# A change to a kernel

A Trainium2 kernel in raw Bass. Each change is traced through the code before it is run; then its result is given, and at the end why.

## The inputs

From the reference program:

~~~python
kernel_name = 'mk_seq_postln_d1_jaxref_r4_864b27'
_drawn_inputs = setup_inputs
def setup_inputs(seed: int=0):
    np.random.seed(seed)
    _w = jnp.asarray
    def _L0_attn_setup():
        import jax, jax.numpy as jnp
        import numpy as np
        B, L, DM = (4, 512, 256)
        key = jax.random.key(seed)
        ks = jax.random.split(key, 13)
        n = lambda k, shape, s=1.0: jax.random.normal(k, shape, dtype=jnp.float32) * s
        W_SCALE = 0.02
        K_SCALE = 0.02
        return {'u': n(ks[0], (B, L, DM)), 'Wq': n(ks[1], (DM, DM), W_SCALE), 'bq': n(ks[2], (DM,), W_SCALE), 'Wk': n(ks[3], (DM, DM), W_SCALE), 'bk': n(ks[4], (DM,), W_SCALE), 'Wv': n(ks[5], (DM, DM), W_SCALE), 'bv': n(ks[6], (DM,), W_SCALE), 'k_kernel': n(ks[7], (DM, L), K_SCALE), 'k_D': n(ks[8], (DM,)), 'ssm_kernel': n(ks[9], (DM, L), K_SCALE), 'D': n(ks[10], (DM,)), 'Wo': n(ks[11], (DM, DM), W_SCALE), 'bo': n(ks[12], (DM,), W_SCALE)}
    _L0_attn_in = _L0_attn_setup()
    def _L0_ffn_setup():
        import jax, jax.numpy as jnp
        import numpy as np
        import math
        BETA = 0.9
        THRESHOLD = 1.0
        NUM_STEPS = 5
        ALPHA = 2.0
        @jax.custom_vjp
        def spike_fn(u):
            return (u > 0).astype(u.dtype)
        def _spike_fwd(u):
            return (spike_fn(u), u)
        def _spike_bwd(u, g):
            s = jnp.pi / 2.0 * ALPHA * u
            return (g * (ALPHA / 2.0) / (1.0 + s * s),)
        spike_fn.defvjp(_spike_fwd, _spike_bwd)
        key = jax.random.key(seed)
        k1, k2, k3 = jax.random.split(key, 3)
        n_embd = 256
        x = jax.random.normal(k1, (4, 512, n_embd), dtype=jnp.float32)
        W_fc = jax.random.normal(k2, (4 * n_embd, n_embd), dtype=jnp.float32) / math.sqrt(n_embd)
        W_proj = jax.random.normal(k3, (n_embd, 4 * n_embd), dtype=jnp.float32) / math.sqrt(4 * n_embd)
        return {'x': x, 'W_fc': W_fc, 'W_proj': W_proj}
    _L0_ffn_in = _L0_ffn_setup()
    _d = {'L0_attn_u': _L0_attn_in['u'], 'L0_attn_Wq': _L0_attn_in['Wq'], 'L0_attn_bq': _L0_attn_in['bq'], 'L0_attn_Wk': _L0_attn_in['Wk'], 'L0_attn_bk': _L0_attn_in['bk'], 'L0_attn_Wv': _L0_attn_in['Wv'], 'L0_attn_bv': _L0_attn_in['bv'], 'L0_attn_k_kernel': _L0_attn_in['k_kernel'], 'L0_attn_k_D': _L0_attn_in['k_D'], 'L0_attn_ssm_kernel': _L0_attn_in['ssm_kernel'], 'L0_attn_D': _L0_attn_in['D'], 'L0_attn_Wo': _L0_attn_in['Wo'], 'L0_attn_bo': _L0_attn_in['bo'], 'L0_ffn_W_fc': _L0_ffn_in['W_fc'], 'L0_ffn_W_proj': _L0_ffn_in['W_proj']}
    _x0 = _d['L0_attn_u']
    _d['L0_attn_u'] = jax.random.normal(jax.random.fold_in(jax.random.key(seed), 1), (16, 512, 256), dtype=_x0.dtype)
    del _x0
    return _d
def setup_inputs(seed=0):
    import zlib
    import numpy as np
    out = dict(_drawn_inputs(seed))
    spreads = {}
    factors = {'L0_attn_bq': 8.0,
     'L0_attn_bk': 8.0,
     'L0_attn_bv': 8.0,
     'L0_attn_k_kernel': 5.25,
     'L0_attn_k_D': 2.704,
     'L0_attn_ssm_kernel': 5.227}
    for name, (base, spread) in spreads.items():
        noise = np.random.default_rng([zlib.crc32(name.encode()), seed]).standard_normal(out[name].shape)
        drawn = base * np.exp(spread * noise) if base else spread * noise
        out[name] = jnp.asarray(drawn.astype(out[name].dtype))
    for name, factor in factors.items():
        out[name] = (out[name] * factor).astype(out[name].dtype)
    return out
~~~

## The kernel

This version passes the check below. Parts that the changes do not touch are left out, as marked.

~~~python
from contextlib import ExitStack
import concourse.bass as bass
from concourse import mybir
ALU = mybir.AluOpType
ACT = mybir.ActivationFunctionType
F32 = mybir.dt.float32
F16 = mybir.dt.float16
BF16 = mybir.dt.bfloat16
I32 = mybir.dt.int32
AX = mybir.AxisListType
P = 128
B, L, D, F = 16, 512, 256, 1024
NI = L // P
DT = D // P
FT = F // P
TOK = B * L
COL = NI * B
CH = 32
NC = D // CH
G = 8
GPC = CH // G
NG = D // G
HG = G // 2
HP = P // 2
QP = P // 4
ROWS = P + D * 2 * L
NCOPY = 16
# ... lines 28 to 30 left out
NU = 8
UP = TOK // NU
BOTH = 4
PIECES = 2
# ... lines 35 to 60 left out
def build(nc, uT, u, wcat, wk_n, wv_n, bias, bo, k1, k2, kd1, kd2, woT, wfT, wpT, out):
    theta = spike_thresholds()
    STAIRS = 2 * len(theta)
    w16_dram = nc.dram_tensor("w16_dram", [P, NC, 2, DT * 3 * CH], F16, kind="Internal").ap()
    ksplit_dram = nc.dram_tensor("ksplit_dram", [2, D * 2 * L], F16, kind="Internal").ap()
    kpad_dram = nc.dram_tensor("kpad_dram", [2, NCOPY, ROWS], F16, kind="Internal").ap()
    with ExitStack() as ctx:
        def sb(name, shape, dt):
            return ctx.enter_context(nc.sbuf_tensor(name, shape, dt))
        def sem(name):
            return ctx.enter_context(nc.semaphore(name))
# ... lines 72 to 76 left out
        u_maxima = sb("u_maxima", [P, NU + 2], F32)
# ... lines 78 to 91 left out
        arena = sb("arena", [P, 628 * KB // 4], F32)
# ... lines 93 to 99 left out
        u16 = part(64, F16, "p (a t n) -> p a t n", a=2, t=DT)
# ... lines 101 to 106 left out
        causal = part(0.25, F16)
        zeros = part(0.25, F16)
        bias_b = part(3, F32, "p (c s d) -> p c s d", c=NC, s=3)
        T = part(6 * 8, F16, "p (k c a n) -> p k c a n", k=6, c=HG, a=2)
# ... lines 111 to 116 stand in the diff
        k_st = part(8, F32, "p (c t n) -> p c t n", c=2, t=DT)
        ksplit = part(8, F16, "p (c t a n) -> p c t a n", c=2, t=DT, a=2)
        w_st = part(6, F32, "p (c x) -> p c x", c=NC)
        wn_st = part(4, F32, "p (c t n) -> p c t n", c=2, t=DT)
# ... lines 121 to 157 left out
        ld_k, ld_w, ld_b, ld_wf, ld_wp, ld_wo = (sem(n) for n in ("ld_k", "ld_w", "ld_b", "ld_wf", "ld_wp", "ld_wo"))
        ld_u = [sem(f"ld_u{n}") for n in range(NU)]
        id_zero, id_done, part_max_done, all_max_done = (
            sem(n) for n in ("id_zero", "id_done", "part_max_done", "all_max_done"))
        u_maxima_done, u_max_done, scales1, scale_u, scales2 = (
            sem(n) for n in ("u_maxima_done", "u_max_done", "scales1", "scale_u", "scales2"))
        part_max2_done, all_max2_done, scales3 = (sem(n) for n in ("part_max2_done", "all_max2_done", "scales3"))
        vlink = sem("vlink")
        w_scaled, w_hi, w_lo, f_hi, f_lo = (sem(n) for n in ("w_scaled", "w_hi", "w_lo", "f_hi", "f_lo"))
        u_hi, u_lo, u_scaled, u_lo_pool = (sem(n) for n in ("u_hi", "u_lo", "u_scaled", "u_lo_pool"))
# ... lines 168 to 175 stand in the diff
            sem(n) for n in ("c1_copied_dve", "c1_half", "c2_half", "c2_widened"))
        ld_wcur = [sem(f"ld_wcur{r}") for r in range(2)]
        proj, proj_read, ktmp_ready, k_hi, k_lo = (sem(n) for n in ("proj", "proj_read", "ktmp_ready", "k_hi", "k_lo"))
        kv_ready, kv_hi, kv_lo, y_ready = (sem(n) for n in ("kv_ready", "kv_hi", "kv_lo", "y_ready"))
        ld_u_seq = [sem(f"ld_u_seq{n}") for n in range(2)]
        u_bo_ready, y_seq_ready, y_turned, yT_ready, wo_done = (
            sem(n) for n in ("u_bo_ready", "y_seq_ready", "y_turned", "yT_ready", "wo_done"))
        sum1_ready, moments1_ready, root1_ready, shift1_ready, x1_ready = (
            sem(n) for n in ("sum1_ready", "moments1_ready", "root1_ready", "shift1_ready", "x1_ready"))
        sum2_ready, moments2_ready, root2_ready, shift2_ready, out_ready = (
            sem(n) for n in ("sum2_ready", "moments2_ready", "root2_ready", "shift2_ready", "out_ready"))
        moments = [sem(f"moments{n}") for n in range(2)]
        var_eps_ready = [sem(f"var_eps_ready{n}") for n in range(2)]
        x_turned, x_hi, x_lo, up_done, relu_ready = (
            sem(n) for n in ("x_turned", "x_hi", "x_lo", "up_done", "relu_ready"))
        square_ready, h_hi, h_lo, down_done, stair, counts_turned = (
            sem(n) for n in ("square_ready", "h_hi", "h_lo", "down_done", "stair", "counts_turned"))
        stored = [sem(f"stored{n}") for n in range(2)]
# ... lines 194 to 197 left out
        POOL_PIECES = (5, 7)
        def quarter_of(a, quarter):
            return a.rearrange("p (m b) -> p m b", b=B)[:, :, 4 * quarter:4 * quarter + 4]
        def dense(a):
# ... lines 202 to 226 stand in the diff
                for s in range(PAIR):
                    step(s, pair * PAIR, True)
            last = (NC // 2 - 1) * PAIR
            for s in range(PAIR):
                step(s, last, s < GPC)
        @block.sync
        def _(sp):
            for c, k in enumerate((k1, k2)):
                sp.dma_start(k_st[:, c], k.rearrange("(t p) n -> p t n", p=P)).then_inc(ld_k, 16)
            sp.dma_start(w_st, wcat).then_inc(ld_w, 16)
            for c, w in enumerate((wk_n, wv_n)):
                sp.dma_start(wn_st[:, c], w.rearrange("(t p) n -> p t n", p=P)).then_inc(ld_w, 16)
            for n in range(NU):
                sp.dma_start(u_st[:, :, n * UP:(n + 1) * UP],
                             uT.rearrange("(t p) n -> p t n", p=P)[:, :, n * UP:(n + 1) * UP]).then_inc(ld_u[n], 16)
            def spread(g):
                at, n = g * SLICE, SLICE // 16
                for conv in range(2):
                    src = ksplit_dram[conv, at:at + SLICE].rearrange("(r n) -> r n", n=n)
                    dst = kpad_dram[conv, :, P + at:P + at + SLICE].rearrange("k (r n) -> r k n", n=n)
                    sp.dma_start(dst, src.unsqueeze(1).to_broadcast([16, NCOPY, n])).then_inc(kpad_out[g % NKP], 16)
            def load_windows(conv, half, g):
                row = HG * 2 * L
# ... lines 250 to 264 stand in the diff
                             ).then_inc(ld_wcur[r], 16)
            sp.wait_ge(w16_out, 16)
            load_w(0, 0)
            load_w(1, 1)
            sp.wait_ge(kpad_zero, 1)
            sp.dma_start(kpad_dram[:, :, 0:P].rearrange("c k n -> (c k) n"), zeros[0:2 * NCOPY, :]).then_inc(kpad_head, 16)
            sp.wait_ge(ksplit_out, 32)
            for g in range(3):
                spread(g)
            sp.wait_ge(kpad_head, 16)
            for conv, g in ((0, 0), (0, 1), (1, 0)):
                for half in range(2):
# ... lines 277 to 288 stand in the diff
                    sp.wait_ge(proj, GPC * (chunk - 1))
# ... lines 290 to 309 stand in the diff
                    sp.dma_start(wp_st, wpT.rearrange("(t p) n -> p t n", p=P)).then_inc(ld_wp, 16)
            sp.dma_start(wo, woT.rearrange("(t p) n -> p t n", p=P)).then_inc(ld_wo, 16)
            sp.dma_start(bo_b[:, 0:D], bo.partition_broadcast(P)).then_inc(ld_wo, 16)
            sp.wait_ge(c2_half, 2 * (NG - 1))
            def load_u(b, r):
                sp.dma_start(u_bo[:, r], u[bass.ds(b * NI, NI)].rearrange("i p n -> p i n")).then_inc(ld_u_seq[r], 16)
            def store(b, r):
                sp.wait_ge(out_ready, b + 1)
                sp.dma_start(out[bass.ds(b * NI, NI)].rearrange("i p n -> p i n"), out_buf[:, r]).then_inc(stored[r], 16)
            def next_u(b, r):
                sp.wait_ge(sum1_ready, b - 1)
# ... lines 321 to 324 left out
            with sp.Fori(0, B // 2 - 2) as pair:
# ... lines 326 to 334 left out
            for r in range(2):
                sp.wait_ge(stored[r], 16 * (B // 2))
        @block.scalar
        def _(act):
# ... lines 339 to 362 left out
            for n in range(NU):
                piece, hi = u_st[:, :, n * UP:(n + 1) * UP], u16[:, 0, :, n * UP:(n + 1) * UP]
                if n in POOL_PIECES:
                    nc.scalar.activation(piece, piece, ACT.Copy, scale=d_scale[:, 0:1]).then_inc(u_scaled, 1)
                    act.wait_ge(u_scaled, POOL_PIECES.index(n) + 1)
# ... lines 368 to 370 left out
            def k_part(quarter, r, n):
                act.wait_ge(ktmp_ready, n + 1)
                nc.scalar.activation(quarter_of(k16[:, r, 0], quarter), dense(ktmp[:, quarter % 2]), ACT.Copy
                                     ).then_inc(k_hi, 1)
            def copy_windows(s, g, half):
                act.wait_ge(c1_masked, 2 * g + half + 1)
                nc.scalar.activation(*shifted(windows1_of(s, half)), ACT.Copy).then_inc(c1_copied, 1)
            def step(s, base, more):
                if not (isinstance(base, int) and base + s == NG - 1):
                    copy_windows(s + 1, base + s + 1, 0)
                    if not (isinstance(base, int) and base + s + 1 >= NG - GPC):
                        copy_windows(s + 1, base + s + 1, 1)
                if more:
                    k_part(s % GPC, (s // GPC + 1) % 2, base + s + GPC)
                act.wait_ge(kv_ready, base + s + 1)
                nc.scalar.activation(kv16[:, s % 2, 0], vbuf[:, s // GPC, group_of(s):group_of(s) + GC], ACT.Copy
                                     ).then_inc(kv_hi, 1)
            act.wait_ge(ksplit_out, 32)
            act.wait_ge(w_lo, 1)
            for quarter in range(GPC):
                k_part(quarter, 0, quarter)
                if quarter < 2:
                    copy_windows(0, 0, quarter)
            with act.Fori(0, NC // 2 - 1) as pair:
                for s in range(PAIR):
                    step(s, pair * PAIR, True)
            for s in range(PAIR):
                step(s, NG - PAIR, s < GPC)
# ... lines 399 to 411 left out
            def hidden_relu(i, f):
                act.wait_ge(up_done, i * FT + f + 1)
                if not isinstance(i, int) or i >= 1:
# ... lines 415 to 420 left out
            def body(i, r, left, turn=None):
                first = isinstance(i, int) and i == 0
                if not first:
# ... lines 424 to 431 left out
                if left:
                    if not first:
# ... lines 434 to 436 left out
                if not first:
# ... lines 438 to 440 left out
            act.wait_ge(y_ready, NG)
# ... lines 442 to 461 left out
        def _(pool):
            nc.gpsimd.memset(ident[:, :], 0.0).then_inc(id_zero, 1)
            nc.gpsimd.memset(zeros, 0.0).then_inc(kpad_zero, 1)
            nc.gpsimd.memset(causal, 1.0).then_inc(id_zero, 1)
# ... lines 466 to 468 left out
            nc.gpsimd.affine_select(out=ident[:, :], in_=ident[:, :], compare_op=ALU.not_equal, fill=1.0,
                                    base=0, pattern=[[-1, P]], channel_multiplier=1).then_inc(id_done, 1)
            nc.gpsimd.affine_select(out=causal, in_=causal, compare_op=ALU.is_ge, fill=0.0,
                                    base=0, pattern=[[1, P]], channel_multiplier=-1).then_inc(id_done, 1)
# ... lines 473 to 475 left out
            nc.gpsimd.partition_all_reduce(all_max[:, 0:NST], part_max[:, 0:NST], P, bass.bass_isa.ReduceOp.max
# ... lines 477 to 484 left out
            nc.gpsimd.partition_all_reduce(u_max[:, :], u_maxima[:, NU:NU + 1], P, bass.bass_isa.ReduceOp.max
                                           ).then_inc(u_max_done, 1)
            def k_part(quarter, r, n):
                pool.wait_ge(k_hi, n + 1)
                nc.gpsimd.tensor_tensor(quarter_of(k16[:, r, 1], quarter), dense(ktmp[:, quarter % 2]),
                                        quarter_of(k16[:, r, 0], quarter), ALU.subtract).then_inc(k_lo, 1)
            def step(s, base, more):
                if more:
                    k_part(s % GPC, (s // GPC + 1) % 2, base + s + GPC)
                pool.wait_ge(kv_hi, base + s + 1)
                nc.gpsimd.tensor_tensor(kv16[:, s % 2, 1], vbuf[:, s // GPC, group_of(s):group_of(s) + GC],
                                        kv16[:, s % 2, 0], ALU.subtract).then_inc(kv_lo, 1)
            def split_u(n):
                pool.wait_ge(u_hi, n + 1)
                cols = slice(n * UP, (n + 1) * UP)
                nc.gpsimd.tensor_tensor(u16[:, 1, :, cols], u_st[:, :, cols], u16[:, 0, :, cols], ALU.subtract
                                        ).then_inc(u_lo_pool, 1)
            for n in POOL_PIECES:
                split_u(n)
            for quarter in range(GPC):
                k_part(quarter, 0, quarter)
            phase1(pool, step)
            pool.wait_ge(part_max2_done, 1)
            nc.gpsimd.partition_all_reduce(all_max[:, cF:cF + 3], part_max[:, cF:cF + 3], P, bass.bass_isa.ReduceOp.max
                                           ).then_inc(all_max2_done, 1)
            def gather(i, r):
                if not isinstance(i, int) or i >= 2:
                    pool.wait_ge(y_turned, i - 1)
                nc.gpsimd.tensor_copy(y_seq[:, r], y_by_token[:, :, :, bass.ds(i, 1)].rearrange("p i d b -> p i (d b)")
                                      ).then_inc(y_seq_ready, 1)
            def add_bo(i, r, nth):
                pool.wait_ge(ld_u_seq[r], 16 * nth)
                nc.gpsimd.tensor_tensor(u_bo[:, r], u_bo[:, r],
                                        bo_b[:, 0:D].unsqueeze(1).to_broadcast([P, NI, D]), ALU.add
# ... lines 519 to 531 left out
            pool.wait_ge(y_ready, NG)
# ... lines 533 to 537 left out
            def body(i, r, nth, left, first=False):
# ... lines 539 to 542 left out
                if not first:
                    root(1, i - 1)
                if left > 1:
                    add_bo(i + 2, r, nth)
# ... lines 547 to 557 left out
        def _(pe):
            def project(quarter, r, n, banks=PA, before=0):
                if not isinstance(n, int) or n > before:
                    pe.wait_ge(proj_read, n - before)
                for b in range(4 * quarter, 4 * quarter + 4):
                    for i in range(NI):
                        o = banks[:, i, b % 4 * P:b % 4 * P + 3 * CH]
                        tok = b * L + i * P
                        k = 0
                        for t in range(DT):
                            for x, w in ((0, 0), (0, 1), (1, 0)):
                                last = nc.tensor.matmul(o, u16[:, x, t, tok:tok + P],
# ... lines 570 to 572 left out
                last.then_inc(proj, 1)
            def convolve(conv, out, data, windows_of, nth, done):
                for half in range(2):
                    if conv == 0 and isinstance(nth, int) and nth > NG - GPC:
                        pe.wait_ge(*((c1_copied_dve, nth - (NG - GPC)) if half else (c1_copied, nth + NG - GPC)))
                    else:
                        pe.wait_ge((c1_copied, c2_copied)[conv], 2 * nth + half - 1)
                    for c in range(HG):
                        ch = half * HG + c
                        k = 0
# ... lines 583 to 589 stand in the diff
                                                        start=(k == 0), stop=(k == 3 * NI - 1))
                                k += 1
                    last.then_inc(done, 1)
            pe.wait_ge(ld_wcur[0], 16)
            for quarter in range(GPC):
                pieces = (quarter + 1) * NU // GPC
                by_pool = sum(n < pieces for n in POOL_PIECES)
                pe.wait_ge(u_lo, pieces - by_pool)
                if by_pool:
                    pe.wait_ge(u_lo_pool, by_pool)
                project(quarter, 0, quarter, PAS[quarter % 2], 1)
            def conv1(s, g, k_ready):
                pe.wait_ge(k_lo, k_ready)
                if not isinstance(g, int) or g >= 2:
# ... lines 604 to 616 stand in the diff
                    if s % GPC == 0:
                        pe.wait_ge(ld_wcur[(s // GPC + 1) % 2], (pair + s // GPC + 1) * 16)
                    project(s % GPC, (s // GPC + 1) % 2, g + GPC, PA, int(first))
                if first:
                    pe.wait_ge(proj_read, GPC)
                conv1(s, g, base + (s // GPC + 1) * GPC)
                if not first:
                    conv2((s - 1) % PAIR, g - 1)
            for s in range(PAIR):
                step(s, 0, True, 0, s == 0)
            for pair in range(1, NC // 2):
                for s in range(PAIR):
                    step(s, pair * PAIR, pair < NC // 2 - 1 or s < GPC, pair)
            conv2(PAIR - 1, NG - 1)
# ... lines 631 to 636 left out
            def turn_y(i, r):
                pe.wait_ge(y_seq_ready, i + 1)
                if not isinstance(i, int) or i >= 2:
# ... lines 640 to 642 left out
            def project_out(i):
                pe.wait_ge(yT_ready, i + 1)
                if not isinstance(i, int) or i >= 1:
                    pe.wait_ge(sum1_ready, i)
                if not isinstance(i, int) or i >= 3:
# ... lines 648 to 658 left out
            def up(i, r, parts):
                pe.wait_ge(x_hi, i + 1)
                pe.wait_ge(x_lo, i + 1)
                for f in parts:
                    if not (isinstance(i, int) and i == 0 and f < 2):
# ... lines 664 to 671 left out
            def down_part(t, f, h, w, first, last):
                return nc.tensor.matmul(PD[:, t], wp16[:, w, f, t * P:(t + 1) * P], h16[:, h, f], start=first, stop=last)
            def down_first(i):
                if not isinstance(i, int) or i >= 1:
# ... lines 676 to 731 left out
        def _(dve):
# ... lines 733 to 737 left out
            def pow2(dst, inv, src, tmp):
                link(nc.vector.tensor_scalar(tmp, src, 1e-12, None, ALU.max))
                link(nc.vector.tensor_scalar(tmp.bitcast(I32), tmp.bitcast(I32), 0x7F800000, None, ALU.bitwise_and))
                link(nc.vector.tensor_scalar(dst.bitcast(I32), tmp.bitcast(I32), -1.0, float(268 << 23),
                                             ALU.mult, ALU.add))
                link(nc.vector.tensor_scalar(inv.bitcast(I32), dst.bitcast(I32), -1.0, float(254 << 23),
                                             ALU.mult, ALU.add))
            nc.vector.memset(T[HP:P].rearrange("p k c a n -> p (k c a) n")[:, :, 0:HP], 0.0).then_inc(t_zero, 1)
            nc.vector.memset(T[QP:HP, 4:6].rearrange("p k c a n -> p (k c a) n")[:, :, 0:QP], 0.0).then_inc(t_zero, 1)
# ... lines 747 to 771 left out
            for n in range(NU):
                dve.wait_ge(ld_u[n], 16)
                max_abs(u_maxima[:, n:n + 1], u_st[:, :, n * UP:(n + 1) * UP])
            nc.vector.tensor_reduce(u_maxima[:, NU:NU + 1], u_maxima[:, 0:NU], AX.X, ALU.max).then_inc(u_maxima_done, 1)
# ... lines 776 to 778 left out
            link(nc.vector.tensor_scalar(scratch[:, 0:1], u_max[:, :], all_max[:, cLV:cLV + 1], all_max[:, cBV:cBV + 1],
                                         ALU.mult, ALU.add))
            link(nc.vector.tensor_scalar(data_max[:, 1:2], u_max[:, :], all_max[:, cLK:cLK + 1], all_max[:, cBK:cBK + 1],
                                         ALU.mult, ALU.add))
            link(nc.vector.tensor_scalar(data_max[:, 2:3], data_max[:, 1:2], all_max[:, cL1:cL1 + 1], scratch[:, 0:1],
                                         ALU.mult, ALU.mult))
            pow2(d_scale[:, 1:3], d_unscale[:, 1:3], data_max[:, 1:3], scratch[:, 1:3])
            uw = read_factor[:, 1:2]
            link(nc.vector.tensor_tensor(uw, d_unscale[:, 0:1], w_unscale[:, cW:cW + 1], ALU.mult))
            nc.vector.tensor_tensor(read_factor[:, 0:1], uw, d_scale[:, 1:2], ALU.mult)
            link(nc.vector.tensor_scalar(scratch[:, 0:1], d_scale[:, 2:3], d_unscale[:, 1:2], w_unscale[:, cK1:cK1 + 1], ALU.mult, ALU.mult))
            link(nc.vector.tensor_tensor(read_factor[:, 2:3], scratch[:, 0:1], uw, ALU.mult))
            nc.vector.tensor_scalar(read_factor[:, 3:4], d_unscale[:, 2:3], w_unscale[:, cK2:cK2 + 1], uw, ALU.mult, ALU.mult)
            nc.vector.tensor_scalar(bias_b[:, :, 1:3], bias_b[:, :, 1:3], d_scale[:, 0:1], w_scale[:, cW:cW + 1],
                                    ALU.mult, ALU.mult)
            nc.vector.tensor_scalar(bias_b[:, :, 0], bias_b[:, :, 0], d_scale[:, 1:2], None, ALU.mult
                                    ).then_inc(scales2, 1)
            dve.wait_ge(scales2, 1)
            def split_u(n):
                dve.wait_ge(u_hi, n + 1)
                cols = slice(n * UP, (n + 1) * UP)
                nc.vector.scalar_tensor_tensor(u16[:, 1, :, cols], u_st[:, :, cols], d_scale[:, 0:1], u16[:, 0, :, cols],
                                               ALU.mult, ALU.subtract).then_inc(u_lo, 1)
            def read_projection(quarter, r, n, chunk, banks=PA):
                dve.wait_ge(proj, n + 1)
                if not isinstance(n, int) or n >= 2:
                    dve.wait_ge(k_lo, n - 1)
                tiles = banks.rearrange("p i (b x) -> p x (i b)", b=4)
# ... lines 807 to 813 stand in the diff
                        nc.vector.scalar_tensor_tensor(dst.rearrange("p (d i) b -> p d (i b)", i=NI), src, read_factor[:, 0:1], bb,
                                                       ALU.mult, ALU.add).then_inc(ktmp_ready, 1)
                    else:
                        last = nc.vector.tensor_tensor(dst.rearrange("p (d i) b -> p d i b", i=NI),
                                                       src.rearrange("p d (i b) -> p d i b", b=4),
                                                       bb.rearrange("p d (i b) -> p d i b", b=4), ALU.add)
                last.then_inc(proj_read, 1)
            def mask(conv, s, g, half):
# ... lines 822 to 834 stand in the diff
                if isinstance(g, int) and g >= NG - GPC:
# ... lines 836 to 849 stand in the diff
                for n in range(quarter * NU // GPC, (quarter + 1) * NU // GPC):
                    if n not in POOL_PIECES:
                        split_u(n)
                if quarter == 0:
                    dve.wait_ge(u_lo, 2)
                if quarter == 1:
                    windows1(0, 0)
                if quarter:
                    read_projection(quarter - 1, 0, quarter - 1, 0, PAS[(quarter - 1) % 2])
            read_projection(GPC - 1, 0, GPC - 1, 0, PAS[(GPC - 1) % 2])
            dve.wait_ge(u_lo, NU - len(POOL_PIECES))
            dve.wait_ge(u_lo_pool, len(POOL_PIECES))
            nc.vector.memset(T3[HP:P].rearrange("p k c a n -> p (k c a) n")[:, :, 0:HP], 0.0).then_inc(t3_zero, 1)
            nc.vector.memset(T3[QP:HP].rearrange("p k c a n -> p (k c a) n")[:, :, 0:QP], 0.0).then_inc(t3_zero, 1)
            def times_v(s, g, n):
                dve.wait_ge(c1_half, 2 * g + 2)
                dve.wait_ge(proj_read, n)
                v = vbuf[:, s // GPC, group_of(s):group_of(s) + GC]
                nc.vector.scalar_tensor_tensor(v, PC1[:, s % 2], read_factor[:, 2:3], v, ALU.mult, ALU.mult
                                               ).then_inc(kv_ready, 1)
            def times_q(s, g):
                dve.wait_ge(c2_half, 2 * g + 2)
                q = qy[:, bass.ds(g * GC, GC)]
                nc.vector.scalar_tensor_tensor(q, PC2[:, s % 2], read_factor[:, 3:4], q, ALU.mult, ALU.mult
                                               ).then_inc(y_ready, 1)
            def step(s, base, more, chunk, first=False):
                g = base + s
                if not (first and s < 2):
# ... lines 878 to 892 stand in the diff
                for s in range(PAIR):
                    step(s, pair * PAIR, True, pair * 2)
            for s in range(PAIR):
                step(s, NG - PAIR, s < GPC, NC - 2)
                if s == GPC - 1:
                    nc.vector.memset(T2[HP:P].rearrange("p k c a n -> p (k c a) n")[:, :, 0:HP], 0.0
                                     ).then_inc(t_zero, 1)
                    nc.vector.memset(T2[QP:HP].rearrange("p k c a n -> p (k c a) n")[:, :, 0:QP], 0.0
                                     ).then_inc(t_zero, 1)
                    dve.wait_ge(t_zero, 4)
# ... lines 903 to 909 stand in the diff
                                    ALU.mult, ALU.mult).then_inc(part_max2_done, 1)
            times_q(PAIR - 2, NG - 2)
            times_q(PAIR - 1, NG - 1)
            dve.wait_ge(all_max2_done, 1)
            pow2(w_scale[:, 3:6], w_unscale[:, 3:6], all_max[:, 3:6], scratch[:, 0:3])
            b32 = relu_scale[:, :].bitcast(I32)
            link(nc.vector.tensor_scalar(b32, w_scale[:, cH:cH + 1].bitcast(I32), 1, None, ALU.logical_shift_right))
            link(nc.vector.tensor_scalar(b32, b32, float(127 << 22), None, ALU.add))
            link(nc.vector.tensor_scalar(b32, b32, 0x7F800000, None, ALU.bitwise_and))
            link(nc.vector.tensor_scalar(read_factor[:, 4:5], relu_scale[:, :], w_unscale[:, cF:cF + 1], 1.0 / X1S, ALU.mult, ALU.mult))
            link(nc.vector.tensor_scalar(scratch[:, 0:1], relu_scale[:, :], relu_scale[:, :], w_scale[:, cP:cP + 1], ALU.mult, ALU.mult))
            for n, edge in enumerate(theta):
                last = nc.vector.tensor_scalar(stair_at[:, n:n + 1], scratch[:, 0:1], edge, None, ALU.mult)
            last.then_inc(scales3, 1)
            dve.wait_ge(f_hi, 1)
            nc.vector.scalar_tensor_tensor(wf16[:, 1], wf_st, w_scale[:, cF:cF + 1], wf16[:, 0],
                                           ALU.mult, ALU.subtract).then_inc(f_lo, 1)
            dve.wait_ge(f_hi, 2)
            nc.vector.scalar_tensor_tensor(wp16[:, 1], wp_st, w_scale[:, cP:cP + 1], wp16[:, 0],
                                           ALU.mult, ALU.subtract).then_inc(f_lo, 1)
# ... lines 930 to 939 left out
            def norm_shift(half, i):
                dve.wait_ge((root1_ready, root2_ready)[half], i + 1)
                nc.vector.scalar_tensor_tensor(neg_mean[:, half], mean_var[:, half, :, 0], -1.0, inv_root[:, half], ALU.mult, ALU.mult
                                               ).then_inc((shift1_ready, shift2_ready)[half], 1)
            def first_sum(i, r):
                dve.wait_ge(wo_done, i + 1)
                dve.wait_ge(u_bo_ready, i + 1)
                if not isinstance(i, int) or i >= 1:
# ... lines 948 to 951 left out
            def split_x(i, r):
                dve.wait_ge(x_hi, i + 1)
                nc.vector.scalar_tensor_tensor(x16[:, r, 1], PT, X1S, x16[:, r, 0], ALU.mult, ALU.subtract
                                               ).then_inc(x_lo, 1)
            def square(i, f):
                dve.wait_ge(relu_ready, i * FT + f + 1)
                if not (isinstance(i, int) and i == 0 and f < 4):
                    dve.wait_ge(h_lo, i * FT + f - 3)
                nc.vector.tensor_tensor(h_square[:, f % 4], relu_h[:, f], relu_h[:, f], ALU.mult).then_inc(square_ready, 1)
# ... lines 961 to 970 left out
            def second_sum(i, r, first):
                dve.wait_ge(counts_turned, i + 1)
                if not first:
                    dve.wait_ge(out_ready, i)
                nc.vector.scalar_tensor_tensor(x2.rearrange("p i n -> p (i n)"), PN.rearrange("p i n -> p (i n)"), 1.0 / len(theta),
                                               x1[:, r].rearrange("p i n -> p (i n)"), ALU.mult, ALU.add
# ... lines 977 to 1029 left out
~~~

## The check

Each version is built for the chip and then run in the instruction-level simulator with its race detector on. The run must end, and the outputs must be finite and agree with the reference within bounds. A version can fail by a data race, a semaphore race, a deadlock, NaN or inf, wrong values, a read of memory that it has not written, or a refusal by the build. The simulator fills memory that was never written with NaN and refuses most reads of bytes that still belong to an earlier tile.

## Change 1, to the kernel above

~~~diff
--- before.py
+++ after.py
@@ -111,6 +111,7 @@
         at[0] = 48 * KB
         T2 = part(2 * 8, F16, "p (k c a n) -> p k c a n", k=2, c=HG, a=2)
         T3 = qy[:, (NC - 2) * CH * COL:].bitcast(F16).rearrange("p (k c a n) -> p k c a n", k=2, c=HG, a=2)
+        T4 = u16[:, :, :, 0:TOK // GPC].rearrange("p k t (c n) -> p k t c n", n=L)
         at[0] = 0
         w16 = part(6, F16, "p (c a x) -> p c a x", c=NC, a=2)
         at[0] = kv_at
@@ -168,8 +169,9 @@
         kpad_zero, kpad_hi, kpad_lo, kpad_head, ksplit_out, w16_out = (
             sem(n) for n in ("kpad_zero", "kpad_hi", "kpad_lo", "kpad_head", "ksplit_out", "w16_out"))
         kpad_out = [sem(f"kpad_out{n}") for n in range(NKP)]
-        t_in = [sem(f"t_in{n}") for n in range(10)]
-        t3_zero = sem("t3_zero")
+        t_in = [sem(f"t_in{n}") for n in range(4)]
+        t2_in = [sem(f"t2_in{n}") for n in range(8)]
+        t3_zero, t4_zero = (sem(n) for n in ("t3_zero", "t4_zero"))
         t_zero, c1_masked, c2_masked, c1_copied, c2_copied = (
             sem(n) for n in ("t_zero", "c1_masked", "c2_masked", "c1_copied", "c2_copied"))
         c1_copied_dve, c1_half, c2_half, c2_widened = (
@@ -202,25 +204,35 @@
             return a.rearrange("p (m b) -> p m b", b=4)
         def group_of(s):
             return (s % GPC) * GC
-        IN_T, IN_T2, IN_T3 = range(3)
-        def place_of(g):
-            if g % 2 and g < NG - 3 * GPC:
-                return IN_T3
-            return IN_T2 if g % 2 == 0 and g >= NG - GPC else IN_T
-        def prepared_ahead(g):
-            return g <= NG - 3 * GPC or g >= NG - GPC
-        def users_of(place, g):
-            return [n for n in range(g) if place_of(n) == place]
+        BASE, LATE, QUERY, TOKENS = range(4)
+        QUERY_UNTIL = NG - 3 * GPC
+        TOKENS_FROM = NG - 2 * GPC
+        def slot_of(g, half):
+            if g >= TOKENS_FROM:
+                return ((LATE if g >= NG - GPC else TOKENS, half) if g % 2 == 0 else (BASE, half))
+            if g < QUERY_UNTIL:
+                return (QUERY, half) if g % 2 else (BASE, half)
+            three = ((BASE, 0), (BASE, 1), (QUERY, 1))
+            return three[(2 * (g - QUERY_UNTIL) + half) % 3]
+        SLOTS = [(place, half) for place in range(4) for half in range(2)]
+        USES = {slot: [(g, h) for g in range(NG) for h in range(2) if slot_of(g, h) == slot] for slot in SLOTS}
+        def use_before(g, half):
+            uses = USES[slot_of(g, half)]
+            n = uses.index((g, half))
+            return uses[n - 1] if n else None
         def windows1_of(s, half):
             return T[:, s % 2 * 2 + half]
         def windows2_of(g, half):
-            return (T[:, 4 + half], T2[:, half], T3[:, half])[place_of(g)]
+            place, nth = slot_of(g, half)
+            if place == TOKENS:
+                return T4[:, nth].rearrange("p t (c a) n -> p t (c a) n", a=2)
+            t = (T[:, 4 + nth], T2[:, nth], T3[:, nth])[place]
+            return t.rearrange("p (t c) a n -> p t (c a) n", t=2)
         def shifted(windows):
             t = windows.rearrange("p c a n -> p (c a) n")
             return t[HP:P, :, HP:L], t[0:HP, :, 0:L - HP]
-        def shifted_quarter(windows):
-            t = windows.rearrange("p c a n -> p (c a) n")
-            return t[QP:HP, :, QP:L], t[0:QP, :, 0:L - QP]
+        def widened(windows, n):
+            return windows[n:2 * n, :, :, n:L], windows[0:n, :, :, 0:L - n]
         PAIR = 2 * GPC
         def phase1(eng, step):
             with eng.Fori(0, NC // 2 - 1) as pair:
@@ -250,15 +262,24 @@
                 first = kpad_dram[conv, 0, P + (2 * g + half) * row:]
                 if conv == 0 and half == 0:
                     sp.wait_ge(kpad_out[g % NKP], 32 * (g // NKP + 1))
-                slot = 4 + 2 * place_of(g) + half if conv else g % 2 * 2 + half
-                windows = windows2_of(g, half) if conv else windows1_of(g, half)
-                parts, pieces = (QP, 1) if conv else (HP, PIECES)
-                run, c = row // pieces, HG // pieces
-                for n in range(pieces):
-                    sp.dma_start(windows[0:parts, n * c:(n + 1) * c].rearrange("p c a n -> p (c a n)"),
-                                 bass.AP(first.tensor, first.offset + n * run,
-                                         [[ROWS - parts // NCOPY, NCOPY], [-1, parts // NCOPY], [1, run]])
-                                 ).then_inc(t_in[slot], 16)
+                run, c = row // PIECES, HG // PIECES
+                if conv:
+                    place, nth = slot_of(g, half)
+                    for n in range(PIECES if place == TOKENS else 1):
+                        windows, size = windows2_of(g, half)[0:QP], run
+                        if place == TOKENS:
+                            windows = windows[:, n].rearrange("p c n -> p (c n)")
+                        else:
+                            windows, size = windows.rearrange("p t c n -> p (t c n)"), row
+                        sp.dma_start(windows, bass.AP(first.tensor, first.offset + n * run,
+                                                      [[ROWS - QP // NCOPY, NCOPY], [-1, QP // NCOPY], [1, size]])
+                                     ).then_inc(t2_in[2 * place + nth], 16)
+                else:
+                    for n in range(PIECES):
+                        sp.dma_start(windows1_of(g, half)[0:HP, n * c:(n + 1) * c].rearrange("p c a n -> p (c a n)"),
+                                     bass.AP(first.tensor, first.offset + n * run,
+                                             [[ROWS - HP // NCOPY, NCOPY], [-1, HP // NCOPY], [1, run]])
+                                     ).then_inc(t_in[g % 2 * 2 + half], 16)
             def load_w(chunk, r):
                 sp.dma_start(wcur[:, r].rearrange("p a t x -> p (a t x)"),
                              w16_dram[:, bass.ds(chunk, 1)].rearrange("p c a x -> p (c a x)")
@@ -277,12 +298,23 @@
                     load_windows(conv, half, g)
             for g in range(3, AHEAD):
                 spread(g)
-            def load_windows2(g):
-                earlier = users_of(place_of(g), g)
-                for half in range(2):
-                    if earlier:
-                        sp.wait_ge(c2_half, 2 * earlier[-1] + half + 1)
-                    load_windows(1, half, g)
+            def load_windows2(g, half):
+                if use_before(g, half):
+                    g0, h0 = use_before(g, half)
+                    sp.wait_ge(c2_half, 2 * g0 + h0 + 1)
+                elif slot_of(g, half)[0] == QUERY:
+                    sp.wait_ge(u_lo, NU - len(POOL_PIECES))
+                    sp.wait_ge(u_lo_pool, len(POOL_PIECES))
+                elif slot_of(g, half)[0] == TOKENS:
+                    sp.wait_ge(proj, GPC * (NC - 1) + 1)
+                elif slot_of(g, half)[0] == LATE:
+                    sp.wait_ge(proj, GPC * NC)
+                    sp.wait_ge(c2_half, 2 * (NG - GPC - 2) + 2)
+                load_windows(1, half, g)
+            def loaded_at(g, half):
+                if use_before(g, half):
+                    return max(g - 1, use_before(g, half)[0] + 1)
+                return 0 if slot_of(g, half)[0] == QUERY else TOKENS_FROM if slot_of(g, half)[0] == TOKENS else g - 1
             for s in range(NG):
                 chunk = s // GPC + 2
                 if s % GPC == 0 and chunk < NC:
@@ -290,20 +322,17 @@
                     load_w(chunk, chunk % 2)
                 if s + AHEAD < NG:
                     spread(s + AHEAD)
-                if s == 0:
-                    sp.wait_ge(u_lo, NU - len(POOL_PIECES))
-                    sp.wait_ge(u_lo_pool, len(POOL_PIECES))
-                    load_windows2(1)
+                second = [(g, half) for g in range(1, NG) for half in range(2) if loaded_at(g, half) == s]
+                for g, half in second:
+                    if not use_before(g, half) and slot_of(g, half)[0] != LATE:
+                        load_windows2(g, half)
                 if s + 2 < NG:
                     for half in range(2):
                         sp.wait_ge(c1_half, 2 * s + half + 1)
                         load_windows(0, half, s + 2)
-                if not prepared_ahead(s):
-                    load_windows2(s)
-                if s and s + 1 < NG and prepared_ahead(s + 1):
-                    if s == NG - GPC - 1:
-                        sp.wait_ge(proj, GPC * NC)
-                    load_windows2(s + 1)
+                for g, half in second:
+                    if use_before(g, half) or slot_of(g, half)[0] == LATE:
+                        load_windows2(g, half)
                 if s == NG - 3:
                     sp.dma_start(wf_st, wfT.rearrange("(t p) n -> p t n", p=P)).then_inc(ld_wf, 16)
                 if s == NG - 2:
@@ -583,7 +612,7 @@
                         for delta in range(NI):
                             cols = (NI - delta) * B
                             for tp, xp in ((0, 0), (0, 1), (1, 0)):
-                                win = windows_of(half)[:, c, tp]
+                                win = windows_of(half, c, tp)
                                 last = nc.tensor.matmul(out[:, ch * COL + delta * B:(ch + 1) * COL],
                                                         win[:, delta * P:(delta + 1) * P],
                                                         data(xp, ch)[:, 0:cols],
@@ -604,13 +633,14 @@
                     pe.wait_ge(kv_ready, g - 1)
                 convolve(0, PC1[:, s % 2], lambda a, ch: k16[:, s // GPC, a,
                                                              group_of(s) + ch * COL:group_of(s) + (ch + 1) * COL],
-                         lambda half: windows1_of(s, half), g + 1, c1_half)
+                         lambda half, c, a: windows1_of(s, half)[:, c, a], g + 1, c1_half)
             def conv2(s, g):
                 pe.wait_ge(kv_lo, g + 1)
                 if not isinstance(g, int) or g >= 2:
                     pe.wait_ge(y_ready, g - 1)
                 convolve(1, PC2[:, s % 2], lambda a, ch: kv16[:, s % 2, a, ch * COL:(ch + 1) * COL],
-                         lambda half: windows2_of(g, half), g + 1, c2_half)
+                         lambda half, c, a: windows2_of(g, half)[:, c // 2, c % 2 * 2 + a],
+                         g + 1, c2_half)
             def step(s, base, more, pair, first=False):
                 g = base + s
                 if more:
@@ -807,7 +837,8 @@
                 for s, dst in ((0, dense(ktmp[:, quarter % 2])), (1, quarter_of(vbuf[:, r], quarter)),
                                (2, quarter_of(qy[:, bass.ds(chunk * CH * COL, CH * COL)], quarter))):
                     if s == 2 and quarter == 0 and chunk >= NC - 2:
-                        dve.wait_ge(c2_half, 2 * users_of(IN_T3, NG)[-1] + chunk - (NC - 2) + 1)
+                        g0, h0 = USES[QUERY, chunk - (NC - 2)][-1]
+                        dve.wait_ge(c2_half, 2 * g0 + h0 + 1)
                     bb = bias_b[:, bass.ds(chunk, 1), s].rearrange("p c d -> p (c d)").to_broadcast([P, CH, NI * 4])
                     src = tiles[:, s * CH:(s + 1) * CH]
                     if s == 0:
@@ -822,13 +853,16 @@
                 if conv == 0:
                     dve.wait_ge(t_in[s % 2 * 2 + half], 8 * PIECES * (g - s % 2) + 16 * PIECES)
                 else:
-                    place = place_of(g)
-                    dve.wait_ge(t_in[4 + 2 * place + half], 16 * (len(users_of(place, g)) + 1))
-                n = QP if conv else HP
-                windows = windows2_of(g, half) if conv else windows1_of(s, half)
-                tri = windows[0:n].rearrange("p c a n -> p (c a) n")[:, :, 0:n]
-                nc.vector.tensor_tensor(tri, tri, causal[0:n, 0:n].unsqueeze(1).to_broadcast([n, 2 * HG, n]),
-                                        ALU.mult).then_inc((c1_masked, c2_masked)[conv], 1)
+                    place, nth = slot_of(g, half)
+                    times = USES[place, nth].index((g, half)) + 1
+                    dve.wait_ge(t2_in[2 * place + nth], 16 * times * (PIECES if place == TOKENS else 1))
+                if conv:
+                    tri, all_taps = windows2_of(g, half)[0:QP, :, :, 0:QP], causal[0:QP, 0:QP]
+                    all_taps = all_taps.unsqueeze(1).unsqueeze(1).to_broadcast([QP, 2, HG, QP])
+                else:
+                    tri = windows1_of(s, half)[0:HP].rearrange("p c a n -> p (c a) n")[:, :, 0:HP]
+                    all_taps = causal[0:HP, 0:HP].unsqueeze(1).to_broadcast([HP, 2 * HG, HP])
+                nc.vector.tensor_tensor(tri, tri, all_taps, ALU.mult).then_inc((c1_masked, c2_masked)[conv], 1)
             def windows1(s, g):
                 for half in range(2):
                     mask(0, s, g, half)
@@ -836,14 +870,30 @@
                     dve.wait_ge(c1_masked, 2 * g + 2)
                     nc.vector.tensor_copy(*shifted(windows1_of(s, 1))).then_inc(c1_copied_dve, 1)
             def windows2(g):
-                for half in range(2):
-                    mask(1, g, g, half)
-                for half in range(2):
+                if g == 1:
+                    dve.wait_ge(t3_zero, 2)
+                if g == TOKENS_FROM:
+                    nc.vector.memset(T4[HP:P].rearrange("p k t x n -> p (k t) x n")[:, :, :, 0:HP], 0.0).then_inc(t4_zero, 1)
+                    nc.vector.memset(T4[QP:HP].rearrange("p k t x n -> p (k t) x n")[:, :, :, 0:QP], 0.0).then_inc(t4_zero, 1)
+                    dve.wait_ge(t4_zero, 2)
+                def widen(half):
                     dve.wait_ge(c2_masked, 2 * g + half + 1)
-                    nc.vector.tensor_copy(*shifted_quarter(windows2_of(g, half))).then_inc(c2_widened, 1)
-                for half in range(2):
+                    nc.vector.tensor_copy(*widened(windows2_of(g, half), QP)).then_inc(c2_widened, 1)
+                def copy(half):
                     dve.wait_ge(c2_widened, 2 * g + half + 1)
-                    nc.vector.tensor_copy(*shifted(windows2_of(g, half))).then_inc(c2_copied, 1)
+                    nc.vector.tensor_copy(*widened(windows2_of(g, half), HP)).then_inc(c2_copied, 1)
+                if QUERY_UNTIL < g < TOKENS_FROM:
+                    for half in range(2):
+                        mask(1, g, g, half)
+                        widen(half)
+                        copy(half)
+                else:
+                    for half in range(2):
+                        mask(1, g, g, half)
+                    for half in range(2):
+                        widen(half)
+                    for half in range(2):
+                        copy(half)
             dve.wait_ge(id_done, 2)
             dve.wait_ge(t_zero, 2)
             for quarter in range(GPC):
@@ -878,15 +928,12 @@
                     times_q((s - 2) % PAIR, g - 2)
                 if not (isinstance(base, int) and g == NG - 1):
                     windows1((s + 1) % PAIR, g + 1)
-                if g:
-                    if g == 2:
-                        dve.wait_ge(t3_zero, 2)
-                    windows2(g - 1)
                 if more:
                     if s % GPC == 0 and not (first and s == 0):
                         dve.wait_ge(kv_lo, g)
                     read_projection(s % GPC, (s // GPC + 1) % 2, g + GPC, chunk + s // GPC + 1)
                 times_v(s, g, base + (s // GPC + 1) * GPC)
+                windows2(g)
             for s in range(PAIR):
                 step(s, 0, True, 0, True)
             for pair in range(1, NC // 2 - 1):
@@ -903,7 +950,6 @@
                 if s == PAIR - 2:
                     dve.wait_ge(ld_wf, 16)
                     max_abs(part_max[:, cF:cF + 1], wf_st)
-            windows2(NG - 1)
             dve.wait_ge(ld_wp, 16)
             max_abs(part_max[:, cP:cP + 1], wp_st)
             nc.vector.tensor_scalar(part_max[:, cH:cH + 1], part_max[:, cF:cF + 1], part_max[:, cF:cF + 1], D * D * 1.001,
~~~

### Trace

**Step 1. The diff in order.**
- Adds T4, a view of `u16[:, :, :, 0:2048]`, both hi and lo parts, as [P, 2, 2, 4, 512].
- `t_in` shrinks to 4; `t2_in[8]` and `t4_zero` are new.
- `place_of` becomes `slot_of`, per half, over BASE (T 4..5), LATE (T2), QUERY (T3 in qy), TOKENS (T4); window views become [p, 2, 4, 512].
- `load_windows` uses `t2_in`; TOKENS takes two DMAs.
- SP: `load_windows2` per half, and a `loaded_at` schedule.
- PE: `windows_of(half, c, a)`.
- DVE: the qy guard, mask, `windows2`, and its position at the end of step g; the final `windows2(NG-1)` is removed.

**Step 2. Slots by hand.** NG=32, GPC=4, QUERY_UNTIL=20, TOKENS_FROM=24. Below 20, even g uses BASE and odd g uses QUERY. Then (20,0) B0, (20,1) B1, (21,0) Q1, (21,1) B0, (22,0) B1, (22,1) Q1, (23,0) B0, (23,1) B1. TOKENS holds 24 and 26, LATE 28 and 30, BASE 25, 27, 29, 31.

**Step 3. Shapes.** A half has 4 channels x 2 x 512, eight rows. `[:, c // 2, c % 2 * 2 + a]` reaches row 2c+a in both layouts. In T4, t is a stride of 8192 elements, and the two DMAs of `run` = 2048 elements fill t=0 and t=1. The mask operands are both [32,2,4,32]. Counts: a TOKENS use adds 32 and the wait is 16*times*2; another use adds 16. These agree.

**Step 4. Does SP or DVE deadlock in the rotation?** (21,1) loads at s=21 after `c2_half` 41, which is conv2(20) half 0 in PE step 21. That needs `c2_copied` 41 from DVE step 20 and `y_ready` 19 from times_q(18), also step 20. Reachable. (22,1) waits 43, from conv2(21) half 0 in PE step 22, whose copy came in DVE step 21 before half 1 was touched. (23,1) waits 45, from conv2(22) half 0, copied in step 22. For g=2 the load waits `c2_half` 1 and 2 from PE step 1, with windows2(0) done in DVE step 0. At s=24 SP waits `proj` 29, and PE step 24 issues that projection first, needing `proj_read` 28 from DVE step 23. No cycle appears.

**Step 5. Are qy chunks 6 and 7 written over live windows?** Chunk 6 overlaps QUERY 0, last used by (19,0): the wait is 39, met in PE step 20, whose conv1(20) needs only windows1(20) and kv_ready 19, both earlier on DVE. Chunk 7 overlaps QUERY 1, last used by (22,1): the wait is 46, met in PE step 23. The `USES[QUERY, chunk - (NC - 2)][-1]` wait closes both.

**Step 6. Is T4 free when it is first filled?** It covers tokens 0..2047, quarter 0. The last quarter 0 projection is n=28 in PE step 24, giving `proj` 29. SP waits `GPC * (NC - 1) + 1` = 29. DVE's memsets in windows2(24) follow `read_projection` of n=28, whose `dve.wait_ge(proj, n + 1)` is 29 too. The DMAs write partitions 0..31 and the memsets 32..127, so they are disjoint. `t4_zero` 2 precedes the widening.

**Step 7. What else owns T4's bytes?** u16 is 64 KiB per partition: a=1,t=1 takes its last 16 KiB. T2 is `at[0] = 48 * KB`, 16 KiB. The lines ahead of `u16 = part(64, ...)`, which set where it starts, are left out; with u16 at the arena's start, T2 is exactly u16[:,1,1]. Two waits printed for LATE support this: `proj` 32 (u16 dead) and, new here, `c2_half` 2*26+2 = 54 (T4 dead). So T4[:,1,1], bytes 48..52 KiB, lies under T2[:,0]. The SP load of (28,h) is ordered after conv2(26) by that 54.

**Step 8. Who else writes T2?** DVE, in code the diff leaves alone: after `step(s, NG - PAIR, s < GPC, NC - 2)` with `s == GPC - 1`, so after g=27, come `nc.vector.memset(T2[HP:P]...[:, :, 0:HP], 0.0)` and the QP:HP memset. Is conv2(26) known finished there? DVE step 27 waits:
- times_q(25): `c2_half` 52.
- windows1(28): `t_in`, whose load waited for `c1_half` of 26.
- read_projection(31): `proj` 32 and `k_lo` 30; that projection is first in PE step 27.
- times_v(27): `c1_half` 56, conv1(27).
- windows2(27): BASE, whose loads waited `c2_half` 51 and 52.

PE step 27 runs project(31), conv1(27), then conv2(26). Nothing above requires `c2_half` 53 or 54; the first DVE wait on 54 is times_q(26), in step 28, after the memset. SP's wait on 54 comes at s=27, after every DMA that DVE has consumed by then.

**Step 9. Do the bytes really meet?** conv2(26) half 1, channels c=2,3, reads T4[:,1,1,:,0:128] on all partitions for delta 0. The memset writes partitions 64..127, columns 0..63 of those same rows, and the second writes 32..63, columns 0..31. T4 already holds zeros there, since widening writes columns from 64 (or 32) only. Values would therefore survive; the accesses remain unordered across PE and DVE. The architecture overview of the Trainium skill says that engines run in parallel and order only through semaphores, and that unsynchronised access to one memory is a hazard. Earlier, T2's bytes were only u16 data, dead once `proj` 32 had been waited on, so the memset was ordered then.

**Step 10. Remaining places.** (26,h) reloads TOKENS after `c2_half` 49 and 50, correct. The `t3_zero` wait moved to g==1, before QUERY is first widened. windows2(0) in step 0 uses BASE, covered by `t_zero` 2. The memset of T4 as p (k t) x n merges regular strides and has few dimensions. Three semaphores more is small.

**Step 11. Weighing.** Loads, counts and the rotation hold. The finding is the T2 memset after step 27 against conv2(26) reading T4 half 1, with no semaphore path between them on any schedule. It changes no value, so a data race report is the forecast. The remaining doubt is the unseen placement of u16, which the new 54 wait strongly supports.

Verdict before the run: it fails with a data race (chance of passing: 13 in 100).

### Result

The version failed with a data race.

~~~text
RaceCondition: Single-core race (core 0)
WRITE(arena) without proper synchronization with prior op READ(arena) which is PE instruction #8330, but this WRITE is only synchronized with PE instructions through #8256.
Prior Instruction I-10306 :  PE Matmult out=[dt.float32@ps_set+3456:[[4096, 128], [1, 64]]] in=[dt.float16@arena_set+50816:[[80384, 128], [1, 64]], dt.float16@arena_set+24576:[[80384, 128], [1, 128]]] start_tensor_calc=False stop_tensor_calc=False tile_size=(128, 128) tile_position=(0, 0) 
Current Instruction I-13177 : DVE Memset out=[dt.uint32@arena_set+2584576:[[40192, 64], [256, 16], [1, 32]]] mode=Const constant=0  update:S[t_zero]++1
~~~

## Trying a fix

Steps 8 and 9 found it: the DVE Memset is the one of `T2[HP:P]`, and PE #8330 reads arena offset 24576, channel 6 of conv2(26) in T4[:,1,1]. DVE is ordered only through #8256. The memset has to follow `c2_half` 54.

~~~diff
--- before.py
+++ after.py
@@ -943,4 +943,5 @@
                 step(s, NG - PAIR, s < GPC, NC - 2)
                 if s == GPC - 1:
+                    dve.wait_ge(c2_half, 2 * (NG - GPC - 2) + 2)
                     nc.vector.memset(T2[HP:P].rearrange("p k c a n -> p (k c a) n")[:, :, 0:HP], 0.0
                                      ).then_inc(t_zero, 1)
~~~

Waiting for 54 puts both T2 memsets after the last T4 read. No cycle appears: conv2(26) needs `c2_copied` 54, `kv_lo` 27 and `y_ready` 25, all supplied by DVE work of step 26 or earlier. The later 55 and 56 are ordered behind 54. SP already waits 54 before it fills T2 and loads `wf_st`. The remaining doubt is a second race in the left-out buffer placements. Chance of passing: 87 in 100.

The patched version passed the check.

The run confirms the first try: a wait for `c2_half` 54 clears the reported race and the check passes; it was not run on a chip. The patch cures the fault. It gives up only the two memsets' overlap with conv2(26), since times_q(26) waits 54 next. They could also go into `windows2(28)`, which follows that wait in step 28 (not run). "all supplied by DVE work" is false for `kv_lo` 27: Pool posts it, after times_v(26).

## Why change 1 failed

The rule comes from the message: a write needs a semaphore path after another engine's earlier reads of the same bytes. Before the change, the `proj` 32 that read_projection(31) waits for covered the last reads of those `u16` bytes, so the clear of `T2` was ordered. By the code it writes zeros over zeros; values on a chip would likely survive (not run).

The trace in hindsight. Steps 7 to 9 decided it. Step 5 has one false statement: "needs only windows1(20) and kv_ready 19". conv1(20) also waits `k_lo` 24 (base 16 plus 2*4), which Pool meets after the read in DVE step 19, so the conclusion stands. Step 7 rested on the left-out placement of `u16`; the message settles it, since element 24576 is 3*8192, `u16[:, 1, 1]` with `u16` at the arena start. The patched version passed with the rotation of slots untouched, which supports the slot numbers of step 2 and the waits of step 4.

To carry over. When a dead region is given a new use, list every later writer of the bytes it shares with other views, memsets as well as loads, and check that each is ordered after the new last reader on another engine, by a wait of its own engine or by a chain of semaphores that reaches it. A wait on another engine, like SP's for 54 here, does not help a writer that no such chain reaches.
